# A change to a kernel

A Trainium2 kernel in raw Bass. Each change is traced through the code before it is run; then its result is given, and at the end why.

## The inputs

From the reference program:

~~~python
kernel_name = 'mk_seq_postln_d2_jaxref_r8_41e072'
~~~

The reference program's inputs, by name, type and shape:

~~~text
L0_attn_hidden_states: float32 [8, 256, 512]
L0_attn_q_a_w: float32 [512, 192]
L0_attn_q_a_norm_w: float32 [192]
L0_attn_q_b_w: float32 [192, 6144]
L0_attn_kv_a_w: float32 [512, 128]
L0_attn_kv_a_norm_w: float32 [64]
L0_attn_kv_b_w: float32 [64, 8192]
L0_attn_o_w: float32 [4096, 512]
L0_attn_idx_wq_w: float32 [512, 2048]
L0_attn_idx_wk_w: float32 [512, 128]
L0_attn_idx_weights_w: float32 [512, 16]
L0_ffn_gate_qweight: int32 [64, 1376]
L0_ffn_gate_scales: float16 [4, 1376]
L0_ffn_gate_zeros: int32 [4, 172]
L0_ffn_up_qweight: int32 [64, 1376]
L0_ffn_up_scales: float16 [4, 1376]
L0_ffn_up_zeros: int32 [4, 172]
L0_ffn_down_qweight: int32 [172, 512]
L0_ffn_down_scales: float16 [11, 512]
L0_ffn_down_zeros: int32 [11, 64]
L1_attn_Wq: float32 [512, 512]
L1_attn_Wk: float32 [128, 512]
L1_attn_Wv: float32 [128, 512]
L1_attn_Wo: float32 [512, 512]
L1_attn_bo: float32 [512]
L1_ffn_W: float32 [512, 512]
L1_ffn_lora_A: float32 [32, 512]
L1_ffn_lora_B: float32 [512, 32]
L1_ffn_magnitude: float32 [512]
~~~

## The kernel

This version passes the check below. Parts that the changes do not touch are left out, as marked.

~~~python
from contextlib import ExitStack
import numpy as np
import concourse.bass as bass
from concourse import mybir
F32 = mybir.dt.float32
F16 = mybir.dt.float16
BF16 = mybir.dt.bfloat16
I32 = mybir.dt.int32
F32R = mybir.dt.float32r
ALU = mybir.AluOpType
ACT = mybir.ActivationFunctionType
AX = mybir.AxisListType
P = 128
B, S, D = 8, 256, 512
TOK = B * S
NT = TOK // P
KT = D // P
H, NOPE, ROPE, VD = 32, 128, 64, 128
QR, KVR = 192, 64
IH, ID, TOPK = 16, 128, 128
A1N = QR + KVR + ROPE
HC = 4
NC = H // HC
N = NT * NC
QSCALE = float((NOPE + ROPE) ** -0.5)
FI = 1376
FM = -(-FI // P)
FLAST = FI - (FM - 1) * P
UNITS = 3 * FM
QUARTER = TOK // 4
KVH, G, HD = 8, 4, 16
R = 32
EPS = 1e-5
MASKED = -1.0e30
NOT_CAUSAL = -3.0e38
TAKEN = -3.4e38
ROUNDS = TOPK // 8
TOPK_STEPS = ROUNDS + 2
TABLES = 9 * 16
HALF = QR - P
AHEAD = 10
def pairs(ap, n):
    return ap.rearrange("p (h i two) -> p h i two", h=n, two=2)
def rows_of(ap):
    return ap.rearrange("(k p) n -> p k n", p=P)
def build(nc, a, out):
    ctx = ExitStack()
    with ctx:
        build_in(nc, ctx, a, out)
def build_in(nc, ctx, a, out):
    pe, act, dve, pool, sync = nc.tensor, nc.scalar, nc.vector, nc.gpsimd, nc.sync
    sems = {}
    def sem(name):
        if name not in sems:
            sems[name] = ctx.enter_context(nc.semaphore(name))
        return sems[name]
    def sb(stack, name, shape, dt=F32):
        return stack.enter_context(nc.sbuf_tensor(name, shape, dt))
    X = sb(ctx, "X", [P, NT, D])
    ident = sb(ctx, "ident", [P, P])
    PS = ctx.enter_context(nc.psum_tensor("PS", [P, 8, 512], F32))
    minus_half = sb(ctx, "minus_half", [P, 2])
    RING = 3
    qpack = [sb(ctx, f"qpack{i}", [P, 512], I32) for i in range(RING)]
    zrep = [sb(ctx, f"zrep{i}", [P, 512], F16) for i in range(RING)]
    gsc = [sb(ctx, f"gsc{i}", [P, 512], F16) for i in range(RING)]
    nib_par = sb(ctx, "nib_par", [P, 2], I32)
# ... lines 68 to 70 left out
    zeros_dram = nc.dram_tensor("zeros", (UNITS, 512), F16, kind="Internal").ap()
# ... lines 72 to 98 left out
    XT = [sb(idx, f"XT{i}", [P, KT, S]) for i in range(2)]
# ... lines 100 to 137 left out
    l1w = ExitStack()
    wo = sb(l1w, "wo", [P, KT, D])
    bo_b = sb(l1w, "bo_b", [P, D])
    Wf = sb(l1w, "Wf", [P, KT, D])
    ffn = ExitStack()
    sq = sb(ffn, "sq", [P, KT, D])
    la = sb(ffn, "la", [R, D])
    lb = sb(ffn, "lb", [R, D])
    mag = sb(ffn, "mag", [P, KT])
    ccol = sb(ffn, "ccol", [P, KT])
    cdiag = sb(ffn, "cdiag", [P, KT, P])
    ones = sb(ffn, "ones", [P, P])
    ints = sb(ffn, "ints", [P, 2 * FM, 512], F16)
    scales = sb(ffn, "scales", [P, 2 * FM, 512], F16)
    dints = sb(ffn, "dints", [P, 512], F16)
    Wd = sb(ffn, "Wd", [P, FM, D])
    nib = sb(ffn, "nib", [P, 512], I32)
    wtmp = [sb(ffn, f"wtmp{i}", [P, 512]) for i in range(2)]
    SLOTS = 3
    whi = [sb(ffn, f"whi{i}", [P, KT, P], F32R) for i in range(SLOTS)]
    wlo = [sb(ffn, f"wlo{i}", [P, KT, P], F32R) for i in range(SLOTS)]
    x1h = sb(ffn, "x1h", [P, KT, QUARTER], F32R)
    x1l = sb(ffn, "x1l", [P, KT, QUARTER], F32R)
    inter = sb(ffn, "inter", [P, FM, QUARTER])
    gate = [sb(ffn, f"gate{i}", [P, QUARTER]) for i in range(2)]
    y16 = [sb(ffn, f"y16{i}", [P, D], F16) for i in range(2)]
# ... lines 164 to 190 left out
    LB = 7
    MISC, QB, QTB, SB_, PTB, OB = 0, 1, 3, 4, 6, 7
    XB, WB, GB, UB, DB = 0, 1, 2, 4, 6
    TB2, PJ, GS, GT, GY, OUT = 0, 1, 2, 4, 6, 7
    ORDER = (0, 2, 1, 3)
    def norm_number(stage, t):
        return NT * stage + t if stage < 2 else 2 * NT + 2 * t + stage - 2
    def index_done(eng):
# ... lines 199 to 201 left out
        eng.wait_ge(sem("latT"), NT)
        eng.wait_ge(sem("idx_acc"), IH * B)
        eng.wait_ge(sem("lrstd"), NT)
        eng.wait_ge(sem("zeros"), 16)
    def attention_done(eng):
        eng.wait_ge(sem("oproj"), N)
        eng.wait_ge(sem("attn_normed"), NT)
        eng.wait_ge(sem("pT"), N)
        eng.wait_ge(sem("oT"), N)
        eng.wait_ge(sem("prob"), N)
    def ffn_done(eng):
        eng.wait_ge(sem("ffn_normed"), NT)
        eng.wait_ge(sem("down"), NT)
        eng.wait_ge(sem("weight"), FM)
        eng.wait_ge(sem("Wf"), 1)
    def tensor_index():
        pe.wait_ge(sem("wk_i"), 32)
# ... lines 219 to 396 left out
                    misc_free = (sem("acc"), i - 2)
# ... lines 398 to 402 left out
    def tensor_ffn():
        def x1_transpose(t):
            if t >= 2:
                pe.wait_ge(sem("x1T"), t - 1)
            if t == 9:
                pe.wait_ge(sem("Wf"), 1)
            for k in range(KT):
                m = pe.transpose(PS[:, XB + t % 2, k * P:(k + 1) * P], X[:, t, k * P:(k + 1) * P], ident[:])
            m.then_inc(sem("x1T_ps"), 1)
        def gate_up(q, m):
            s = q * FM + m
            if m == 0:
                pe.wait_ge(sem("x1T"), 4 * q + 4)
            for kind, bk in ((0, GB), (1, UB)):
                v = 2 * s + kind
                pe.wait_ge(sem("wlo"), v + 1)
                hi, lo = whi[v % SLOTS], wlo[v % SLOTS]
                for k in range(KT):
                    pe.matmul(PS[:, bk + s % 2, :], hi[:, k, :], x1h[:, k, :], start=(k == 0), stop=False)
                    pe.matmul(PS[:, bk + s % 2, :], lo[:, k, :], x1h[:, k, :], start=False, stop=False)
                    ins = pe.matmul(PS[:, bk + s % 2, :], hi[:, k, :], x1l[:, k, :], start=False, stop=(k == KT - 1))
                ins.then_inc(sem("gu"), 1)
        def down(t):
            if t % 4 == 0:
                pe.wait_ge(sem("inter"), FM * (t // 4 + 1))
            if t >= 2:
                pe.wait_ge(sem("y16"), t - 1)
            if t == 0:
                pe.wait_ge(sem("weight"), FM)
            for m in range(FM):
                M = P if m < FM - 1 else FLAST
                ins = pe.matmul(PS[:, DB + t % 2, :], inter[0:M, m, (t % 4) * P:(t % 4 + 1) * P], Wd[0:M, m, :],
                                start=(m == 0), stop=(m == FM - 1))
            ins.then_inc(sem("down"), 1)
        def lora_product(k):
            if k == 0:
                pe.wait_ge(sem("lora"), 64)
                pe.wait_ge(sem("x1T"), 8)
            else:
                pe.wait_ge(sem("effW"), k)
            pe.matmul(PS[:, WB, :], la[:, k * P:(k + 1) * P], lb[:], start=True, stop=True).then_inc(sem("BA"), 1)
        def norm_total():
            pe.wait_ge(sem("effW"), KT)
            pe.wait_ge(sem("effW2"), KT)
            pe.wait_ge(sem("ones"), 1)
            for j in range(KT):
                for k in range(KT):
                    m = pe.matmul(PS[:, WB, j:j + 1], sq[:, k, j * P:(j + 1) * P], ones[:, 0:1],
                                  start=(k == 0), stop=(k == KT - 1))
            m.then_inc(sem("adapt_ps"), 1)
        def norm_spread():
            pe.wait_ge(sem("cdiag"), KT)
            for j in range(KT):
                m = pe.matmul(PS[:, WB, j * P:(j + 1) * P], ones[:], cdiag[:, j, :], start=True, stop=True)
            m.then_inc(sem("adapt_ps"), 1)
        for t in range(4):
            x1_transpose(t)
        for q in range(4):
            for m in range(FM):
                gate_up(q, m)
                if q == 1:
                    if m < 2:
                        lora_product(m)
                    elif m == 2:
                        lora_product(2)
                        lora_product(3)
                    elif m == 7:
                        norm_total()
                    elif m == 9:
                        norm_spread()
            for t in range(4 * q, 4 * q + 4):
                if t + 4 < NT:
                    x1_transpose(t + 4)
                down(t)
# ... lines 477 to 549 left out
                          start=True, stop=True).then_inc(sem("gs"), 1)
# ... lines 551 to 591 left out
                    pe.wait_ge(sem("l1w"), 32)
# ... lines 593 to 652 left out
        for part in range(2):
# ... lines 654 to 738 left out
        def attended(i):
            act.wait_ge(sem("pv"), i + 1)
            act.activation(oTh[i % 2][:], PS[:, OB, 0:2 * P].rearrange("p (a n) -> p a n", a=2),
                           ACT.Copy).then_inc(sem("oTh"), 1)
# ... lines 743 to 764 left out
    def scalar_ffn():
        def x1_transposed(t):
            q = t // 4
            act.wait_ge(sem("x1T_ps"), t + 1)
            bank = PS[:, XB + t % 2, :].rearrange("p (k n) -> p k n", k=KT)
            act.activation(x1h[:, :, (t % 4) * P:(t % 4 + 1) * P], bank, ACT.Copy).then_inc(sem("x1h"), 1)
        def weight(v):
            if v >= 8 * FM:
                return
            if v >= SLOTS and v % 2 == 0:
                act.wait_ge(sem("gu"), v - SLOTS + 1)
            act.wait_ge(sem("wtmp"), v + 1)
            act.activation(whi[v % SLOTS][:], wtmp[v % 2][:].rearrange("p (k n) -> p k n", k=KT),
                           ACT.Copy).then_inc(sem("whi"), 1)
        def gate_up(s):
            act.wait_ge(sem("gu"), 2 * s + 1)
            act.activation(gate[s % 2][:], PS[:, GB + s % 2, :], ACT.Silu).then_inc(sem("silu"), 1)
            weight(2 * s + SLOTS)
            weight(2 * s + 1 + SLOTS)
        def lora_square(k):
            act.wait_ge(sem("effW"), k + 1)
            act.activation(sq[:, k, :], Wf[:, k, :], ACT.Square).then_inc(sem("effW2"), 1)
        def down(t):
            act.wait_ge(sem("down"), t + 1)
            if t >= 2:
                act.wait_ge(sem("ffn_added"), t - 1)
            act.activation(y16[t % 2][:], PS[:, DB + t % 2, :], ACT.Copy).then_inc(sem("y16"), 1)
        for v in range(2):
            weight(v)
        for t in range(4):
            x1_transposed(t)
        weight(2)
        for q in range(4):
            for m in range(FM):
                gate_up(q * FM + m)
                if q == 1 and 3 <= m < 7:
                    lora_square(m - 3)
            for t in range(4 * q, 4 * q + 4):
                if t + 4 < NT:
                    x1_transposed(t + 4)
                down(t)
        ffn_done(act)
    def scalar_gqa():
        def transposed(name, t, dst):
            act.wait_ge(sem(name + "_ps"), t + 1)
            act.activation(dst, PS[:, TB2, :].rearrange("p (k n) -> p k n", k=KT), ACT.Copy).then_inc(sem(name), 1)
# ... lines 811 to 876 left out
    def settle(ins):
        settled[0] += 1
        ins.then_inc(sem("vector_settled"), 1)
        dve.wait_ge(sem("vector_settled"), settled[0])
# ... lines 881 to 893 left out
        acc = accs[b % 2][:]
# ... lines 895 to 907 left out
    def vector_layer_norm(stage, t, bank, tag):
        n = norm_number(stage, t)
        k = n % 4
        x = X[:, t, :]
        dve.tensor_tensor(x, x, bank, ALU.add).then_inc(sem(tag + "_added"), 1)
        if stage >= 2 and t >= 2:
            dve.wait_ge(sem(tag + "_normed"), t - 1)
        elif stage >= 2:
            dve.wait_ge(sem("ffn_normed"), NT - 3 + n % 4)
        elif t >= 4:
            dve.wait_ge(sem(tag + "_normed"), t - 3)
        elif stage == 1:
            dve.wait_ge(sem("attn_normed"), NT - 3 + t)
        dve.wait_ge(sem(tag + "_added"), t + 1)
        settle(dve.bn_stats(stat[:, k, :], x))
        settle(dve.bn_aggr(mv[:, k, :], stat[:, k, :]))
        dve.tensor_scalar(stat[:, k, 0:1], mv[:, k, 1:2], EPS, None, ALU.add).then_inc(sem("ln_var"), 1)
# ... lines 925 to 1047 left out
            dve.tensor_tensor(X[:, t, :], X[:, t, :], PS[:, MISC, :], ALU.add).then_inc(sem("acc"), 1)
# ... lines 1049 to 1083 left out
    order = [u for m in range(FM) for u in (m, FM + m)] + [2 * FM + m for m in range(FM)]
    dequants = [[] for _ in range(4 * FM)]
    for n in range(5, UNITS):
        dequants[(n - 5) // 3].append(n)
    def vector_ffn():
        def x1_transposed(t):
            dve.wait_ge(sem("x1h"), t + 1)
            bank = PS[:, XB + t % 2, :].rearrange("p (k n) -> p k n", k=KT)
            cols = slice((t % 4) * P, (t % 4 + 1) * P)
            dve.tensor_tensor(x1l[:, :, cols], bank, x1h[:, :, cols].bitcast(F32), ALU.subtract).then_inc(sem("x1T"), 1)
        def dequant(n):
            u, i = order[n], n % RING
            dve.wait_ge(sem(f"unit{i}"), 32 * (n // RING + 1))
            if n >= 1:
                dve.wait_ge(sem("diff"), n)
            if u > 2 * FM:
                dve.wait_ge(sem("weight"), u - 2 * FM)
            settle(dve.tensor_scalar(nib[:], qpack[i][:], nib_par[:, 0:1], nib_par[:, 1:2], ALU.bitwise_and,
                                     ALU.logical_shift_right))
            dst = dints[:] if u >= 2 * FM else ints[:, u, :]
            dve.tensor_tensor(dst, nib[:], zrep[i][:], ALU.subtract).then_inc(sem("diff"), 1)
        def weight(v):
            if v >= 8 * FM:
                return
            dve.wait_ge(sem("whi"), v + 1)
            dve.tensor_tensor(wlo[v % SLOTS][:], wtmp[v % 2][:].rearrange("p (k n) -> p k n", k=KT),
                              whi[v % SLOTS][:].bitcast(F32), ALU.subtract).then_inc(sem("wlo"), 1)
        def gate_up(s):
            weight(2 * s + SLOTS)
            dve.wait_ge(sem("silu"), s + 1)
            dve.wait_ge(sem("gu"), 2 * s + 2)
            if s % FM == 0 and s:
                dve.wait_ge(sem("down"), 4 * (s // FM))
            dve.tensor_tensor(inter[:, s % FM, :], gate[s % 2][:], PS[:, UB + s % 2, :], ALU.mult).then_inc(sem("inter"), 1)
            weight(2 * s + 1 + SLOTS)
        def lora_product(k):
            dve.wait_ge(sem("BA"), k + 1)
            dve.tensor_tensor(Wf[:, k, :], Wf[:, k, :], PS[:, WB, :], ALU.add).then_inc(sem("effW"), 1)
        def norm_root():
            dve.wait_ge(sem("adapt_ps"), 1)
            dve.tensor_copy(ccol[:], PS[:, WB, 0:KT]).then_inc(sem("ccol"), 1)
        def norm_spread():
            dve.wait_ge(sem("ccol_p"), 2)
            for j in range(KT):
                dve.tensor_scalar(cdiag[:, j, :], ident[:], ccol[:, j:j + 1], None, ALU.mult).then_inc(sem("cdiag"), 1)
        def norm_scale():
            dve.wait_ge(sem("adapt_ps"), 2)
            dve.tensor_tensor(Wf[:], Wf[:], PS[:, WB, :].unsqueeze(1).broadcast_to([P, KT, D]),
                              ALU.mult).then_inc(sem("Wf"), 1)
        def down(t):
            dve.wait_ge(sem("y16"), t + 1)
            vector_layer_norm(1, t, y16[t % 2][:], "ffn")
        for n in range(5):
            dequant(n)
            if n < SLOTS:
                weight(n)
            if n == 1:
                for t in range(4):
                    x1_transposed(t)
        for q in range(4):
            for m in range(FM):
                for n in dequants[q * FM + m]:
                    dequant(n)
                gate_up(q * FM + m)
                if q == 1:
                    if m < 2:
                        lora_product(m)
                    elif m == 2:
                        lora_product(2)
                        lora_product(3)
                    elif m == 8:
                        norm_root()
                    elif m == 9:
                        norm_spread()
                    elif m == 10:
                        norm_scale()
            for t in range(4 * q, 4 * q + 4):
                if t + 4 < NT:
                    x1_transposed(t + 4)
                down(t)
# ... lines 1164 to 1197 left out
                dve.wait_ge(sem("gs"), 2 * i + a_ + 1)
# ... lines 1199 to 1268 left out
    def gpsimd_rstd(n):
        pool.wait_ge(sem("ln_var"), n + 1)
        pool.tensor_tensor(rstd[:, n % 4, :], stat[:, n % 4, 0:1], minus_half[:, 0:1], ALU.pow).then_inc(sem("ln_rstd"), 1)
    def gpsimd_layer_norm(stage, t, tag):
        n = norm_number(stage, t)
        gpsimd_rstd(n)
        pool.wait_ge(sem("ln_rstd"), n + 1)
        pool.tensor_scalar(X[:, t, :], X[:, t, :], mv[:, n % 4, 0:1], rstd[:, n % 4, :], ALU.subtract,
                           ALU.mult).then_inc(sem(tag + "_normed"), 1)
# ... lines 1278 to 1302 left out
    def gpsimd_ffn():
        def weight(v):
            if v >= 8 * FM:
                return
            s, kind = divmod(v, 2)
            m = s % FM
            if s < FM:
                pool.wait_ge(sem("diff"), order.index(kind * FM + m) + 1)
                group = (m + 1).bit_length() - 1
                pool.wait_ge(sem(f"scale{group}"), 32 * min(2 ** group, FM + 1 - 2 ** group))
            if v >= 2:
                pool.wait_ge(sem("wlo"), v - 1)
            pool.tensor_tensor(wtmp[v % 2][:], ints[:, kind * FM + m, :], scales[:, kind * FM + m, :],
                               ALU.mult).then_inc(sem("wtmp"), 1)
        def dequant(n):
            if order[n] < 2 * FM:
                return
            pool.wait_ge(sem("diff"), n + 1)
            m = order[n] - 2 * FM
            pool.wait_ge(sem(f"gsc{n % RING}"), 16 * ((n - 2 * FM) // RING + 1))
            pool.tensor_tensor(Wd[:, m, :], dints[:], gsc[n % RING][:], ALU.mult).then_inc(sem("weight"), 1)
        for v in range(SLOTS):
            weight(v)
        for q in range(4):
            for m in range(FM):
                s = q * FM + m
                for n in dequants[s]:
                    dequant(n)
                weight(2 * s + SLOTS)
                weight(2 * s + 1 + SLOTS)
                if q == 1 and m == 0:
                    pool.memset(ones[:], 1.0).then_inc(sem("ones"), 1)
                if q == 1 and m == 8:
                    pool.wait_ge(sem("ccol"), 1)
                    pool.tensor_tensor(ccol[:], ccol[:], minus_half[:, 0:1].broadcast_to([P, KT]),
                                       ALU.pow).then_inc(sem("ccol_p"), 1)
                    pool.wait_ge(sem("ccol_p"), 1)
                    pool.tensor_tensor(ccol[:], ccol[:], mag[:], ALU.mult).then_inc(sem("ccol_p"), 1)
            for t in range(4 * q, 4 * q + 4):
                gpsimd_layer_norm(1, t, "ffn")
        ffn_done(pool)
# ... lines 1344 to 1350 left out
                pool.wait_ge(sem("l1w"), 32)
# ... lines 1352 to 1385 left out
        sync.dma_start(ident[:], a["ident"]).then_inc(sem("tables"), 16)
# ... lines 1387 to 1399 left out
        sync.dma_start(nib_par[:], a["nib_par"]).then_inc(sem("tables"), 16)
# ... lines 1401 to 1406 left out
                sync.dma_start(zraw[:], a["zrep"]).then_inc(sem("zraw"), 16)
# ... lines 1408 to 1417 left out
    def sync_ffn():
        def load_unit(n):
            v, i = order[n], n % RING
            sync.dma_start(qpack[i][:], a["qpack"][v]).then_inc(sem(f"unit{i}"), 16)
            sync.dma_start(zrep[i][:], zeros_dram[v].partition_broadcast(P)).then_inc(sem(f"unit{i}"), 16)
            if v >= 2 * FM:
                if n - RING >= 2 * FM:
                    sync.wait_ge(sem("weight"), n - RING - 2 * FM + 1)
                sync.dma_start(gsc[i][:], a["gsc"][v].partition_broadcast(P)).then_inc(sem(f"gsc{i}"), 16)
        def load_scales(n):
            if n < 2 * FM:
                m = n // 2
                group = (m + 1).bit_length() - 1
                sync.dma_start(scales[:, order[n], :], a["gsc"][order[n]].partition_broadcast(P)).then_inc(sem(f"scale{group}"), 16)
        def dequant(n):
            load_scales(n + 3)
            if n + RING < UNITS:
                sync.wait_ge(sem("diff"), n + 1)
                load_unit(n + RING)
# ... lines 1437 to 1439 left out
        for n in range(3):
            load_scales(n)
        for n in range(5):
            dequant(n)
        for s in range(2 * FM):
            for n in dequants[s]:
                dequant(n)
            if s == FM - 1:
                sync.dma_start(la[:], a["lora_A"]).then_inc(sem("lora"), 16)
                sync.dma_start(lb[:], a["lora_BT"]).then_inc(sem("lora"), 16)
                sync.dma_start(Wf[:], rows_of(a["ffnWT"])).then_inc(sem("lora"), 16)
                sync.dma_start(mag[:], a["mag"]).then_inc(sem("lora"), 16)
                sync.dma_start(wo[:], rows_of(a["woT"])).then_inc(sem("l1w"), 16)
                sync.dma_start(bo_b[:], a["bo"].partition_broadcast(P)).then_inc(sem("l1w"), 16)
# ... lines 1454 to 1464 left out
                sync.wait_ge(sem("gs"), 2 * (16 * (b - 1) + 7) + 2)
# ... lines 1466 to 1508 left out
def kernel(**inputs):
# ... lines 1510 to 1513 left out
    arrays = {}
# ... lines 1515 to 1546 left out
    def units(name, down):
        qw, zw, sc = (g[f"L0_ffn_{name}_{w}"] for w in ("qweight", "zeros", "scales"))
        qw, zw = np.repeat(qw, 8, axis=0), np.repeat(zw, 8, axis=1)
        if down:
            qw = np.pad(qw, ((0, FM * P - FI), (0, 0)))
            return qw.reshape(FM, P, D), zw, sc
        pad = ((0, 0), (0, FM * P - FI))
        qw, zw, sc = (np.pad(w, pad) for w in (qw, zw, sc))
        qw = qw.reshape(KT, P, FM, P).transpose(2, 1, 0, 3).reshape(FM, P, 512)
        zw, sc = (w.reshape(KT, FM, P).transpose(1, 0, 2).reshape(FM, 512) for w in (zw, sc))
        return qw, zw, sc
    parts = [units("gate", False), units("up", False), units("down", True)]
    for n, name in enumerate(("qpack", "zrep", "gsc")):
        arrays[name] = np.concatenate([p[n] for p in parts], axis=0)
    wq = g["L1_attn_Wq"].T.reshape(D, KVH, G, HD).transpose(0, 2, 1, 3).reshape(D, D)
# ... lines 1562 to 1570 left out
    for name, arr in arrays.items():
        arr = np.ascontiguousarray(arr)
        feeds["in_" + name] = arr
        args[name] = nc.dram_tensor("in_" + name, arr.shape, mybir.dt.from_np(arr.dtype), kind="ExternalInput").ap()
    out = nc.dram_tensor("out_x", (TOK, D), F32, kind="ExternalOutput").ap()
# ... lines 1576 to 1579 left out
~~~

## The check

Each version is built for the chip and then run in the instruction-level simulator with its race detector on. The run must end, and the outputs must be finite and agree with the reference within bounds. A version can fail by a data race, a semaphore race, a deadlock, NaN or inf, wrong values, a read of memory that it has not written, or a refusal by the build. The simulator fills memory that was never written with NaN and refuses most reads of bytes that still belong to an earlier tile.

## Change 1, to the kernel above

~~~diff
--- before.py
+++ after.py
@@ -39,6 +39,7 @@
 TABLES = 9 * 16
 HALF = QR - P
 AHEAD = 10
+ADAPT = FM + 1
 def pairs(ap, n):
     return ap.rearrange("p (h i two) -> p h i two", h=n, two=2)
 def rows_of(ap):
@@ -61,9 +62,10 @@
     PS = ctx.enter_context(nc.psum_tensor("PS", [P, 8, 512], F32))
     minus_half = sb(ctx, "minus_half", [P, 2])
     RING = 3
-    qpack = [sb(ctx, f"qpack{i}", [P, 512], I32) for i in range(RING)]
-    zrep = [sb(ctx, f"zrep{i}", [P, 512], F16) for i in range(RING)]
-    gsc = [sb(ctx, f"gsc{i}", [P, 512], F16) for i in range(RING)]
+    packed = sb(ctx, "packed", [P, 3 * 512 + 6 * 256])
+    qpack = [packed[:, 512 * i:512 * i + 512].bitcast(I32) for i in range(RING)]
+    zrep = [packed[:, 1536 + 256 * i:1792 + 256 * i].bitcast(F16) for i in range(RING)]
+    gsc = [packed[:, 2304 + 256 * i:2560 + 256 * i].bitcast(F16) for i in range(RING)]
     nib_par = sb(ctx, "nib_par", [P, 2], I32)
     stat = sb(ctx, "stat", [P, 4, 6])
     mv = sb(ctx, "mv", [P, 4, 2])
@@ -140,26 +142,30 @@
     bo_b = sb(l1w, "bo_b", [P, D])
     Wf = sb(l1w, "Wf", [P, KT, D])
     ffn = ExitStack()
-    sq = sb(ffn, "sq", [P, KT, D])
+    sq = packed[:, 0:KT * D].rearrange("p (k n) -> p k n", k=KT)
     la = sb(ffn, "la", [R, D])
     lb = sb(ffn, "lb", [R, D])
     mag = sb(ffn, "mag", [P, KT])
     ccol = sb(ffn, "ccol", [P, KT])
     cdiag = sb(ffn, "cdiag", [P, KT, P])
     ones = sb(ffn, "ones", [P, P])
-    ints = sb(ffn, "ints", [P, 2 * FM, 512], F16)
-    scales = sb(ffn, "scales", [P, 2 * FM, 512], F16)
+    ints = sb(ffn, "ints", [P, 2, FM, KT, P], F32R)
+    gs16 = sb(ffn, "gs16", [P, 2, FM, KT], F16)
+    gs = sb(ffn, "gs", [P, 2, FM, KT])
     dints = sb(ffn, "dints", [P, 512], F16)
-    Wd = sb(ffn, "Wd", [P, FM, D])
+    wtmp = sb(ffn, "wtmp", [P, D])
+    Wdh = sb(ffn, "Wdh", [P, FM, D], F32R)
+    Wdl = sb(ffn, "Wdl", [P, FM, D], F32R)
     nib = sb(ffn, "nib", [P, 512], I32)
-    wtmp = [sb(ffn, f"wtmp{i}", [P, 512]) for i in range(2)]
-    SLOTS = 3
-    whi = [sb(ffn, f"whi{i}", [P, KT, P], F32R) for i in range(SLOTS)]
-    wlo = [sb(ffn, f"wlo{i}", [P, KT, P], F32R) for i in range(SLOTS)]
     x1h = sb(ffn, "x1h", [P, KT, QUARTER], F32R)
     x1l = sb(ffn, "x1l", [P, KT, QUARTER], F32R)
-    inter = sb(ffn, "inter", [P, FM, QUARTER])
-    gate = [sb(ffn, f"gate{i}", [P, QUARTER]) for i in range(2)]
+    part = [[sb(ffn, f"part{kind}{i}", [P, QUARTER]) for i in range(2)] for kind in range(2)]
+    gate = sb(ffn, "gate", [P, QUARTER])
+    up = sb(ffn, "up", [P, QUARTER])
+    inter = sb(ffn, "inter", [P, QUARTER])
+    HELD = 3
+    inth = [sb(ffn, f"inth{i}", [P, QUARTER], F32R) for i in range(HELD)]
+    intl = [sb(ffn, f"intl{i}", [P, QUARTER], F32R) for i in range(HELD)]
     y16 = [sb(ffn, f"y16{i}", [P, D], F16) for i in range(2)]
     ffn.close()
     gqa = ExitStack()
@@ -190,7 +196,7 @@
     l1w.close()
     LB = 7
     MISC, QB, QTB, SB_, PTB, OB = 0, 1, 3, 4, 6, 7
-    XB, WB, GB, UB, DB = 0, 1, 2, 4, 6
+    YB, DB = 0, 4
     TB2, PJ, GS, GT, GY, OUT = 0, 1, 2, 4, 6, 7
     ORDER = (0, 2, 1, 3)
     def norm_number(stage, t):
@@ -203,6 +209,12 @@
         eng.wait_ge(sem("idx_acc"), IH * B)
         eng.wait_ge(sem("lrstd"), NT)
         eng.wait_ge(sem("zeros"), 16)
+    def held_free(eng, s):
+        q, m = divmod(s - HELD, FM)
+        if m == FM - 1:
+            eng.wait_ge(sem("down"), 4 * q + 4)
+        else:
+            eng.wait_ge(sem("down_part"), (FM - 1) * q + m + 1)
     def attention_done(eng):
         eng.wait_ge(sem("oproj"), N)
         eng.wait_ge(sem("attn_normed"), NT)
@@ -212,7 +224,6 @@
     def ffn_done(eng):
         eng.wait_ge(sem("ffn_normed"), NT)
         eng.wait_ge(sem("down"), NT)
-        eng.wait_ge(sem("weight"), FM)
         eng.wait_ge(sem("Wf"), 1)
     def tensor_index():
         pe.wait_ge(sem("wk_i"), 32)
@@ -402,78 +413,103 @@
         attention_done(pe)
     def tensor_ffn():
         def x1_transpose(t):
-            if t >= 2:
-                pe.wait_ge(sem("x1T"), t - 1)
-            if t == 9:
-                pe.wait_ge(sem("Wf"), 1)
+            if t >= 4 and t % 4 < 2:
+                pe.wait_ge(sem("y_act"), 4 * FM * (t // 4) - 1 + t % 4)
+            elif t >= 4:
+                pe.wait_ge(sem("y_dve"), 4 * FM * (t // 4) - 3 + t % 4)
             for k in range(KT):
-                m = pe.transpose(PS[:, XB + t % 2, k * P:(k + 1) * P], X[:, t, k * P:(k + 1) * P], ident[:])
+                m = pe.transpose(PS[:, YB + t % 4, k * P:(k + 1) * P], X[:, t, k * P:(k + 1) * P], ident[:])
             m.then_inc(sem("x1T_ps"), 1)
-        def gate_up(q, m):
-            s = q * FM + m
-            if m == 0:
-                pe.wait_ge(sem("x1T"), 4 * q + 4)
-            for kind, bk in ((0, GB), (1, UB)):
-                v = 2 * s + kind
-                pe.wait_ge(sem("wlo"), v + 1)
-                hi, lo = whi[v % SLOTS], wlo[v % SLOTS]
-                for k in range(KT):
-                    pe.matmul(PS[:, bk + s % 2, :], hi[:, k, :], x1h[:, k, :], start=(k == 0), stop=False)
-                    pe.matmul(PS[:, bk + s % 2, :], lo[:, k, :], x1h[:, k, :], start=False, stop=False)
-                    ins = pe.matmul(PS[:, bk + s % 2, :], hi[:, k, :], x1l[:, k, :], start=False, stop=(k == KT - 1))
-                ins.then_inc(sem("gu"), 1)
-        def down(t):
-            if t % 4 == 0:
-                pe.wait_ge(sem("inter"), FM * (t // 4 + 1))
-            if t >= 2:
-                pe.wait_ge(sem("y16"), t - 1)
-            if t == 0:
-                pe.wait_ge(sem("weight"), FM)
-            for m in range(FM):
-                M = P if m < FM - 1 else FLAST
-                ins = pe.matmul(PS[:, DB + t % 2, :], inter[0:M, m, (t % 4) * P:(t % 4 + 1) * P], Wd[0:M, m, :],
-                                start=(m == 0), stop=(m == FM - 1))
-            ins.then_inc(sem("down"), 1)
+        def products(s, kind):
+            q, m = divmod(s, FM)
+            v = 2 * s + kind
+            if q == 0:
+                pe.wait_ge(sem("diff"), unit_at[(kind, m)] + 1)
+            for k in range(KT):
+                if m == 0 and kind == 0:
+                    pe.wait_ge(sem("x1T"), 4 * q + 4)
+                elif k < 2:
+                    pe.wait_ge(sem("y_act"), 2 * v - 1 + k)
+                else:
+                    pe.wait_ge(sem("y_dve"), 2 * v - 3 + k)
+                if s == ADAPT + 1 and kind == 0:
+                    pe.wait_ge(sem("effW"), k + 1)
+                if s == ADAPT + 7 and kind == 0 and k == 0:
+                    pe.wait_ge(sem("ccol"), 1)
+                if s == ADAPT + 9 and kind == 0 and k == 0:
+                    pe.wait_ge(sem("Wf"), 1)
+                pe.matmul(PS[:, YB + k, :], ints[:, kind, m, k, :], x1h[:, k, :], start=True, stop=False)
+                pe.matmul(PS[:, YB + k, :], ints[:, kind, m, k, :], x1l[:, k, :], start=False,
+                          stop=True).then_inc(sem("y"), 1)
+        def down(s, half):
+            q, m = divmod(s, FM)
+            M = P if m < FM - 1 else FLAST
+            if half == 0:
+                pe.wait_ge(sem("inter_lo"), s + 1)
+                if q == 0:
+                    pe.wait_ge(sem("weight_lo"), m + 1)
+            for i in (2 * half, 2 * half + 1):
+                cols = slice(i * P, (i + 1) * P)
+                if m == 0 and q >= 1:
+                    pe.wait_ge(sem("y16"), 4 * (q - 1) + i + 1)
+                bank = PS[:, DB + i, :]
+                pe.matmul(bank, inth[s % HELD][0:M, cols], Wdh[0:M, m, :], start=(m == 0), stop=False)
+                pe.matmul(bank, inth[s % HELD][0:M, cols], Wdl[0:M, m, :], start=False, stop=False)
+                ins = pe.matmul(bank, intl[s % HELD][0:M, cols], Wdh[0:M, m, :], start=False, stop=(m == FM - 1))
+                if m == FM - 1:
+                    ins.then_inc(sem("down"), 1)
+                elif half == 1 and i == 3:
+                    ins.then_inc(sem("down_part"), 1)
         def lora_product(k):
+            if k < 2:
+                pe.wait_ge(sem("y_act"), 4 * ADAPT + 3 + k)
+            else:
+                pe.wait_ge(sem("y_dve"), 4 * ADAPT + 1 + k)
             if k == 0:
                 pe.wait_ge(sem("lora"), 64)
-                pe.wait_ge(sem("x1T"), 8)
-            else:
-                pe.wait_ge(sem("effW"), k)
-            pe.matmul(PS[:, WB, :], la[:, k * P:(k + 1) * P], lb[:], start=True, stop=True).then_inc(sem("BA"), 1)
+            pe.matmul(PS[:, YB + k, :], la[:, k * P:(k + 1) * P], lb[:], start=True, stop=True).then_inc(sem("BA"), 1)
         def norm_total():
-            pe.wait_ge(sem("effW"), KT)
             pe.wait_ge(sem("effW2"), KT)
             pe.wait_ge(sem("ones"), 1)
+            pe.wait_ge(sem("y_act"), 4 * (ADAPT + 6) + 3)
             for j in range(KT):
                 for k in range(KT):
-                    m = pe.matmul(PS[:, WB, j:j + 1], sq[:, k, j * P:(j + 1) * P], ones[:, 0:1],
+                    m = pe.matmul(PS[:, YB, j:j + 1], sq[:, k, j * P:(j + 1) * P], ones[:, 0:1],
                                   start=(k == 0), stop=(k == KT - 1))
             m.then_inc(sem("adapt_ps"), 1)
         def norm_spread():
             pe.wait_ge(sem("cdiag"), KT)
+            pe.wait_ge(sem("y_act"), 4 * (ADAPT + 8) + 3)
             for j in range(KT):
-                m = pe.matmul(PS[:, WB, j * P:(j + 1) * P], ones[:], cdiag[:, j, :], start=True, stop=True)
+                m = pe.matmul(PS[:, YB, j * P:(j + 1) * P], ones[:], cdiag[:, j, :], start=True, stop=True)
             m.then_inc(sem("adapt_ps"), 1)
         for t in range(4):
             x1_transpose(t)
         for q in range(4):
             for m in range(FM):
-                gate_up(q, m)
-                if q == 1:
-                    if m < 2:
-                        lora_product(m)
-                    elif m == 2:
-                        lora_product(2)
-                        lora_product(3)
-                    elif m == 7:
-                        norm_total()
-                    elif m == 9:
-                        norm_spread()
-            for t in range(4 * q, 4 * q + 4):
-                if t + 4 < NT:
-                    x1_transpose(t + 4)
-                down(t)
+                s = q * FM + m
+                late = s - 1 if m == 0 else s - 2
+                if q and m == 0:
+                    for t in range(4 * q, 4 * q + 4):
+                        x1_transpose(t)
+                    down(s - 2, 0)
+                    down(s - 2, 1)
+                products(s, 0)
+                if late >= 0 and not (q and m == 1) and not (q == 0 and m < 2):
+                    down(late, 0)
+                products(s, 1)
+                if late >= 0 and not (q and m == 1) and not (q == 0 and m < 2):
+                    down(late, 1)
+                if s == ADAPT:
+                    for k in range(KT):
+                        lora_product(k)
+                elif s == ADAPT + 6:
+                    norm_total()
+                elif s == ADAPT + 8:
+                    norm_spread()
+        for s in (4 * FM - 2, 4 * FM - 1):
+            down(s, 0)
+            down(s, 1)
         ffn_done(pe)
     def tensor_gqa():
         misc_free = [None]
@@ -764,45 +800,64 @@
         attention_done(act)
     def scalar_ffn():
         def x1_transposed(t):
-            q = t // 4
             act.wait_ge(sem("x1T_ps"), t + 1)
-            bank = PS[:, XB + t % 2, :].rearrange("p (k n) -> p k n", k=KT)
+            bank = PS[:, YB + t % 4, :].rearrange("p (k n) -> p k n", k=KT)
             act.activation(x1h[:, :, (t % 4) * P:(t % 4 + 1) * P], bank, ACT.Copy).then_inc(sem("x1h"), 1)
-        def weight(v):
-            if v >= 8 * FM:
-                return
-            if v >= SLOTS and v % 2 == 0:
-                act.wait_ge(sem("gu"), v - SLOTS + 1)
-            act.wait_ge(sem("wtmp"), v + 1)
-            act.activation(whi[v % SLOTS][:], wtmp[v % 2][:].rearrange("p (k n) -> p k n", k=KT),
-                           ACT.Copy).then_inc(sem("whi"), 1)
-        def gate_up(s):
-            act.wait_ge(sem("gu"), 2 * s + 1)
-            act.activation(gate[s % 2][:], PS[:, GB + s % 2, :], ACT.Silu).then_inc(sem("silu"), 1)
-            weight(2 * s + SLOTS)
-            weight(2 * s + 1 + SLOTS)
+        def weight_hi(m):
+            act.wait_ge(sem("weight"), m + 1)
+            act.activation(Wdh[:, m, :], wtmp[:], ACT.Copy).then_inc(sem("weight_hi"), 1)
+        def scaled(s, kind):
+            m, v = s % FM, 2 * s + kind
+            for k in range(2):
+                act.wait_ge(sem("y"), 4 * v + k + 1)
+                if k == 0 and v >= 2:
+                    act.wait_ge(sem("summed"), v - 1)
+                act.activation(part[kind][k][:], PS[:, YB + k, :], ACT.Copy,
+                               scale=gs[:, kind, m, k:k + 1]).then_inc(sem("y_act"), 1)
+        def silu(s):
+            act.wait_ge(sem("summed"), 2 * s + 1)
+            act.activation(gate[:], gate[:], ACT.Silu).then_inc(sem("silu"), 1)
+        def inter_hi(s):
+            act.wait_ge(sem("inter"), s + 1)
+            if s >= HELD:
+                held_free(act, s)
+            act.activation(inth[s % HELD][:], inter[:], ACT.Copy).then_inc(sem("inter_hi"), 1)
         def lora_square(k):
             act.wait_ge(sem("effW"), k + 1)
+            if k == 0:
+                act.wait_ge(sem("diff"), UNITS)
+                act.wait_ge(sem("weight"), FM)
             act.activation(sq[:, k, :], Wf[:, k, :], ACT.Square).then_inc(sem("effW2"), 1)
-        def down(t):
+        def y_half(t):
             act.wait_ge(sem("down"), t + 1)
             if t >= 2:
                 act.wait_ge(sem("ffn_added"), t - 1)
-            act.activation(y16[t % 2][:], PS[:, DB + t % 2, :], ACT.Copy).then_inc(sem("y16"), 1)
-        for v in range(2):
-            weight(v)
+            act.activation(y16[t % 2][:], PS[:, DB + t % 4, :], ACT.Copy).then_inc(sem("y16"), 1)
         for t in range(4):
             x1_transposed(t)
-        weight(2)
+        act.wait_ge(sem("gs"), 1)
         for q in range(4):
             for m in range(FM):
-                gate_up(q * FM + m)
-                if q == 1 and 3 <= m < 7:
-                    lora_square(m - 3)
-            for t in range(4 * q, 4 * q + 4):
-                if t + 4 < NT:
-                    x1_transposed(t + 4)
-                down(t)
+                s = q * FM + m
+                if q and m == 0:
+                    inter_hi(s - 1)
+                    for t in range(4 * q, 4 * q + 4):
+                        x1_transposed(t)
+                scaled(s, 0)
+                if m:
+                    inter_hi(s - 1)
+                if q and m == 1:
+                    for t in range(4 * q - 4, 4 * q):
+                        y_half(t)
+                scaled(s, 1)
+                if q == 0:
+                    weight_hi(m)
+                silu(s)
+                if ADAPT < s <= ADAPT + KT:
+                    lora_square(s - ADAPT - 1)
+        inter_hi(4 * FM - 1)
+        for t in range(12, 16):
+            y_half(t)
         ffn_done(act)
     def scalar_gqa():
         def transposed(name, t, dst):
@@ -1081,86 +1136,92 @@
             if 2 <= i < N + 2:
                 attended(i - 2)
         attention_done(dve)
-    order = [u for m in range(FM) for u in (m, FM + m)] + [2 * FM + m for m in range(FM)]
-    dequants = [[] for _ in range(4 * FM)]
-    for n in range(5, UNITS):
-        dequants[(n - 5) // 3].append(n)
+    order = [u for m in range(FM) for u in (m, FM + m, 2 * FM + m)]
+    unit_at = {divmod(u, FM): n for n, u in enumerate(order)}
     def vector_ffn():
         def x1_transposed(t):
             dve.wait_ge(sem("x1h"), t + 1)
-            bank = PS[:, XB + t % 2, :].rearrange("p (k n) -> p k n", k=KT)
+            bank = PS[:, YB + t % 4, :].rearrange("p (k n) -> p k n", k=KT)
             cols = slice((t % 4) * P, (t % 4 + 1) * P)
             dve.tensor_tensor(x1l[:, :, cols], bank, x1h[:, :, cols].bitcast(F32), ALU.subtract).then_inc(sem("x1T"), 1)
         def dequant(n):
-            u, i = order[n], n % RING
+            (kind, m), i = divmod(order[n], FM), n % RING
             dve.wait_ge(sem(f"unit{i}"), 32 * (n // RING + 1))
             if n >= 1:
                 dve.wait_ge(sem("diff"), n)
-            if u > 2 * FM:
-                dve.wait_ge(sem("weight"), u - 2 * FM)
-            settle(dve.tensor_scalar(nib[:], qpack[i][:], nib_par[:, 0:1], nib_par[:, 1:2], ALU.bitwise_and,
+            if kind == 2 and m:
+                dve.wait_ge(sem("weight"), m)
+            settle(dve.tensor_scalar(nib[:], qpack[i], nib_par[:, 0:1], nib_par[:, 1:2], ALU.bitwise_and,
                                      ALU.logical_shift_right))
-            dst = dints[:] if u >= 2 * FM else ints[:, u, :]
-            dve.tensor_tensor(dst, nib[:], zrep[i][:], ALU.subtract).then_inc(sem("diff"), 1)
-        def weight(v):
-            if v >= 8 * FM:
-                return
-            dve.wait_ge(sem("whi"), v + 1)
-            dve.tensor_tensor(wlo[v % SLOTS][:], wtmp[v % 2][:].rearrange("p (k n) -> p k n", k=KT),
-                              whi[v % SLOTS][:].bitcast(F32), ALU.subtract).then_inc(sem("wlo"), 1)
-        def gate_up(s):
-            weight(2 * s + SLOTS)
-            dve.wait_ge(sem("silu"), s + 1)
-            dve.wait_ge(sem("gu"), 2 * s + 2)
-            if s % FM == 0 and s:
-                dve.wait_ge(sem("down"), 4 * (s // FM))
-            dve.tensor_tensor(inter[:, s % FM, :], gate[s % 2][:], PS[:, UB + s % 2, :], ALU.mult).then_inc(sem("inter"), 1)
-            weight(2 * s + 1 + SLOTS)
+            dst = dints[:] if kind == 2 else ints[:, kind, m, :, :].rearrange("p k n -> p (k n)")
+            dve.tensor_tensor(dst, nib[:], zrep[i], ALU.subtract).then_inc(sem("diff"), 1)
+        def scaled(s, kind):
+            m, v = s % FM, 2 * s + kind
+            for k in range(2, KT):
+                acc = part[kind][k - 2][:]
+                dve.wait_ge(sem("y"), 4 * v + k + 1)
+                dve.wait_ge(sem("y_act"), 2 * v + k - 1)
+                dve.scalar_tensor_tensor(acc, PS[:, YB + k, :], gs[:, kind, m, k:k + 1], acc, ALU.mult,
+                                         ALU.add).then_inc(sem("y_dve"), 1)
+        def inter_lo(s):
+            dve.wait_ge(sem("inter_hi"), s + 1)
+            dve.tensor_tensor(intl[s % HELD][:], inter[:], inth[s % HELD][:].bitcast(F32),
+                              ALU.subtract).then_inc(sem("inter_lo"), 1)
         def lora_product(k):
             dve.wait_ge(sem("BA"), k + 1)
-            dve.tensor_tensor(Wf[:, k, :], Wf[:, k, :], PS[:, WB, :], ALU.add).then_inc(sem("effW"), 1)
+            dve.tensor_tensor(Wf[:, k, :], Wf[:, k, :], PS[:, YB + k, :], ALU.add).then_inc(sem("effW"), 1)
         def norm_root():
             dve.wait_ge(sem("adapt_ps"), 1)
-            dve.tensor_copy(ccol[:], PS[:, WB, 0:KT]).then_inc(sem("ccol"), 1)
+            dve.tensor_copy(ccol[:], PS[:, YB, 0:KT]).then_inc(sem("ccol"), 1)
         def norm_spread():
             dve.wait_ge(sem("ccol_p"), 2)
             for j in range(KT):
                 dve.tensor_scalar(cdiag[:, j, :], ident[:], ccol[:, j:j + 1], None, ALU.mult).then_inc(sem("cdiag"), 1)
         def norm_scale():
             dve.wait_ge(sem("adapt_ps"), 2)
-            dve.tensor_tensor(Wf[:], Wf[:], PS[:, WB, :].unsqueeze(1).broadcast_to([P, KT, D]),
+            dve.tensor_tensor(Wf[:], Wf[:], PS[:, YB, :].unsqueeze(1).broadcast_to([P, KT, D]),
                               ALU.mult).then_inc(sem("Wf"), 1)
-        def down(t):
+        def norm(t):
             dve.wait_ge(sem("y16"), t + 1)
             vector_layer_norm(1, t, y16[t % 2][:], "ffn")
-        for n in range(5):
-            dequant(n)
-            if n < SLOTS:
-                weight(n)
-            if n == 1:
-                for t in range(4):
-                    x1_transposed(t)
+        dve.wait_ge(sem("gs16"), 16)
+        dve.tensor_copy(gs[:], gs16[:]).then_inc(sem("gs"), 1)
+        dequant(0)
+        dequant(1)
+        for t in range(4):
+            x1_transposed(t)
+        dequant(2)
         for q in range(4):
             for m in range(FM):
-                for n in dequants[q * FM + m]:
-                    dequant(n)
-                gate_up(q * FM + m)
-                if q == 1:
-                    if m < 2:
-                        lora_product(m)
-                    elif m == 2:
-                        lora_product(2)
-                        lora_product(3)
-                    elif m == 8:
-                        norm_root()
-                    elif m == 9:
-                        norm_spread()
-                    elif m == 10:
-                        norm_scale()
-            for t in range(4 * q, 4 * q + 4):
-                if t + 4 < NT:
-                    x1_transposed(t + 4)
-                down(t)
+                s = q * FM + m
+                if q and m == 0:
+                    inter_lo(s - 1)
+                    for t in range(4 * q, 4 * q + 4):
+                        x1_transposed(t)
+                if q == 0 and m + 1 < FM:
+                    dequant(3 * m + 3)
+                scaled(s, 0)
+                if q == 0 and m + 1 < FM:
+                    dequant(3 * m + 4)
+                if m:
+                    inter_lo(s - 1)
+                scaled(s, 1)
+                if q == 0 and m + 1 < FM:
+                    dequant(3 * m + 5)
+                if q and 1 <= m <= 4:
+                    norm(4 * q - 5 + m)
+                if s == ADAPT:
+                    for k in range(KT):
+                        lora_product(k)
+                elif s == ADAPT + 6:
+                    norm_root()
+                elif s == ADAPT + 7:
+                    norm_spread()
+                elif s == ADAPT + 8:
+                    norm_scale()
+        inter_lo(4 * FM - 1)
+        for t in range(12, 16):
+            norm(t)
         ffn_done(dve)
     def vector_gqa():
         def k_parts(b, bank):
@@ -1301,45 +1362,46 @@
                 gpsimd_rstd(i - 3 - (NC - 1) * NT)
         attention_done(pool)
     def gpsimd_ffn():
-        def weight(v):
-            if v >= 8 * FM:
-                return
-            s, kind = divmod(v, 2)
-            m = s % FM
-            if s < FM:
-                pool.wait_ge(sem("diff"), order.index(kind * FM + m) + 1)
-                group = (m + 1).bit_length() - 1
-                pool.wait_ge(sem(f"scale{group}"), 32 * min(2 ** group, FM + 1 - 2 ** group))
-            if v >= 2:
-                pool.wait_ge(sem("wlo"), v - 1)
-            pool.tensor_tensor(wtmp[v % 2][:], ints[:, kind * FM + m, :], scales[:, kind * FM + m, :],
-                               ALU.mult).then_inc(sem("wtmp"), 1)
-        def dequant(n):
-            if order[n] < 2 * FM:
-                return
+        def weight(m):
+            n = unit_at[(2, m)]
             pool.wait_ge(sem("diff"), n + 1)
-            m = order[n] - 2 * FM
-            pool.wait_ge(sem(f"gsc{n % RING}"), 16 * ((n - 2 * FM) // RING + 1))
-            pool.tensor_tensor(Wd[:, m, :], dints[:], gsc[n % RING][:], ALU.mult).then_inc(sem("weight"), 1)
-        for v in range(SLOTS):
-            weight(v)
+            pool.wait_ge(sem(f"gsc{n % RING}"), 16 * (m + 1))
+            if m:
+                pool.wait_ge(sem("weight_lo"), m)
+            pool.tensor_tensor(wtmp[:], dints[:], gsc[n % RING], ALU.mult).then_inc(sem("weight"), 1)
+            pool.wait_ge(sem("weight_hi"), m + 1)
+            pool.tensor_tensor(Wdl[:, m, :], wtmp[:], Wdh[:, m, :].bitcast(F32), ALU.subtract).then_inc(sem("weight_lo"), 1)
+        def summed(s, kind):
+            pool.wait_ge(sem("y_dve"), 4 * s + 2 * kind + 2)
+            if s and not kind:
+                pool.wait_ge(sem("inter"), s)
+            pool.tensor_tensor((gate, up)[kind][:], part[kind][0][:], part[kind][1][:], ALU.add).then_inc(sem("summed"), 1)
+        def inter_product(s):
+            pool.wait_ge(sem("silu"), s + 1)
+            pool.wait_ge(sem("summed"), 2 * s + 2)
+            if s:
+                pool.wait_ge(sem("inter_lo"), s)
+            pool.tensor_tensor(inter[:], gate[:], up[:], ALU.mult).then_inc(sem("inter"), 1)
         for q in range(4):
             for m in range(FM):
                 s = q * FM + m
-                for n in dequants[s]:
-                    dequant(n)
-                weight(2 * s + SLOTS)
-                weight(2 * s + 1 + SLOTS)
-                if q == 1 and m == 0:
+                summed(s, 0)
+                summed(s, 1)
+                inter_product(s)
+                if q == 0:
+                    weight(m)
+                if q and 1 <= m <= 4:
+                    gpsimd_layer_norm(1, 4 * q - 5 + m, "ffn")
+                if s == ADAPT:
                     pool.memset(ones[:], 1.0).then_inc(sem("ones"), 1)
-                if q == 1 and m == 8:
+                if s == ADAPT + 6:
                     pool.wait_ge(sem("ccol"), 1)
                     pool.tensor_tensor(ccol[:], ccol[:], minus_half[:, 0:1].broadcast_to([P, KT]),
                                        ALU.pow).then_inc(sem("ccol_p"), 1)
                     pool.wait_ge(sem("ccol_p"), 1)
                     pool.tensor_tensor(ccol[:], ccol[:], mag[:], ALU.mult).then_inc(sem("ccol_p"), 1)
-            for t in range(4 * q, 4 * q + 4):
-                gpsimd_layer_norm(1, t, "ffn")
+        for t in range(12, 16):
+            gpsimd_layer_norm(1, t, "ffn")
         ffn_done(pool)
     def gpsimd_gqa():
         for i in range(3):
@@ -1418,39 +1480,25 @@
     def sync_ffn():
         def load_unit(n):
             v, i = order[n], n % RING
-            sync.dma_start(qpack[i][:], a["qpack"][v]).then_inc(sem(f"unit{i}"), 16)
-            sync.dma_start(zrep[i][:], zeros_dram[v].partition_broadcast(P)).then_inc(sem(f"unit{i}"), 16)
+            sync.dma_start(qpack[i], a["qpack"][v]).then_inc(sem(f"unit{i}"), 16)
+            sync.dma_start(zrep[i], zeros_dram[v].partition_broadcast(P)).then_inc(sem(f"unit{i}"), 16)
             if v >= 2 * FM:
-                if n - RING >= 2 * FM:
-                    sync.wait_ge(sem("weight"), n - RING - 2 * FM + 1)
-                sync.dma_start(gsc[i][:], a["gsc"][v].partition_broadcast(P)).then_inc(sem(f"gsc{i}"), 16)
-        def load_scales(n):
-            if n < 2 * FM:
-                m = n // 2
-                group = (m + 1).bit_length() - 1
-                sync.dma_start(scales[:, order[n], :], a["gsc"][order[n]].partition_broadcast(P)).then_inc(sem(f"scale{group}"), 16)
-        def dequant(n):
-            load_scales(n + 3)
-            if n + RING < UNITS:
-                sync.wait_ge(sem("diff"), n + 1)
-                load_unit(n + RING)
+                if v > 2 * FM:
+                    sync.wait_ge(sem("weight"), v - 2 * FM)
+                sync.dma_start(gsc[i], a["gsc"][v - 2 * FM].partition_broadcast(P)).then_inc(sem(f"gsc{i}"), 16)
         for n in range(RING):
             load_unit(n)
         attention_done(sync)
-        for n in range(3):
-            load_scales(n)
-        for n in range(5):
-            dequant(n)
-        for s in range(2 * FM):
-            for n in dequants[s]:
-                dequant(n)
-            if s == FM - 1:
-                sync.dma_start(la[:], a["lora_A"]).then_inc(sem("lora"), 16)
-                sync.dma_start(lb[:], a["lora_BT"]).then_inc(sem("lora"), 16)
-                sync.dma_start(Wf[:], rows_of(a["ffnWT"])).then_inc(sem("lora"), 16)
-                sync.dma_start(mag[:], a["mag"]).then_inc(sem("lora"), 16)
-                sync.dma_start(wo[:], rows_of(a["woT"])).then_inc(sem("l1w"), 16)
-                sync.dma_start(bo_b[:], a["bo"].partition_broadcast(P)).then_inc(sem("l1w"), 16)
+        sync.dma_start(gs16[:], a["gs16"]).then_inc(sem("gs16"), 16)
+        for n in range(RING, UNITS):
+            sync.wait_ge(sem("diff"), n - RING + 1)
+            load_unit(n)
+        sync.dma_start(la[:], a["lora_A"]).then_inc(sem("lora"), 16)
+        sync.dma_start(lb[:], a["lora_BT"]).then_inc(sem("lora"), 16)
+        sync.dma_start(Wf[:], rows_of(a["ffnWT"])).then_inc(sem("lora"), 16)
+        sync.dma_start(mag[:], a["mag"]).then_inc(sem("lora"), 16)
+        sync.dma_start(wo[:], rows_of(a["woT"])).then_inc(sem("l1w"), 16)
+        sync.dma_start(bo_b[:], a["bo"].partition_broadcast(P)).then_inc(sem("l1w"), 16)
         ffn_done(sync)
     def sync_gqa():
         def stack_parts(name, b, hi, lo, dst, first, second, third):
@@ -1553,11 +1601,13 @@
         pad = ((0, 0), (0, FM * P - FI))
         qw, zw, sc = (np.pad(w, pad) for w in (qw, zw, sc))
         qw = qw.reshape(KT, P, FM, P).transpose(2, 1, 0, 3).reshape(FM, P, 512)
-        zw, sc = (w.reshape(KT, FM, P).transpose(1, 0, 2).reshape(FM, 512) for w in (zw, sc))
-        return qw, zw, sc
+        zw = zw.reshape(KT, FM, P).transpose(1, 0, 2).reshape(FM, 512)
+        return qw, zw, sc.reshape(KT, FM, P).transpose(2, 1, 0)
     parts = [units("gate", False), units("up", False), units("down", True)]
-    for n, name in enumerate(("qpack", "zrep", "gsc")):
+    for n, name in enumerate(("qpack", "zrep")):
         arrays[name] = np.concatenate([p[n] for p in parts], axis=0)
+    arrays["gs16"] = np.stack([p[2] for p in parts[:2]], axis=1)
+    arrays["gsc"] = parts[2][2]
     wq = g["L1_attn_Wq"].T.reshape(D, KVH, G, HD).transpose(0, 2, 1, 3).reshape(D, D)
     arrays["wqkv"] = np.concatenate([wq, g["L1_attn_Wk"].T, g["L1_attn_Wv"].T], axis=1)
     arrays["woT"] = g["L1_attn_Wo"].T
~~~

### Trace

1. The diff in order.
 - `ADAPT = FM + 1`. FI = 1376, so FM = 11, FLAST = 96, ADAPT = 12, UNITS = 33.
 - `qpack`, `zrep` and `gsc` become slices of one tensor `packed` of 3072 words. `sq` becomes words 0:2048 of it.
 - `ints` becomes F32R [P,2,11,4,128]. `scales`, `Wd`, `whi`, `wlo` leave. `gs16`, `gs`, `Wdh`, `Wdl`, one `wtmp`, `part`, `gate`, `up`, one `inter`, and three each of `inth`/`intl` enter.
 - PSUM banks: YB = 0..3 for products, DB = 4..7 for down. `held_free` is new, and `ffn_done` drops the weight wait.
 - Tensor: `products`, split `down`, moved adapter work. Semaphores `y`, `y_act`, `y_dve`, `down_part`, `inter_lo`, `weight_lo`.
 - Scalar: `weight_hi`, `scaled`, `silu`, `inter_hi`, `y_half`.
 - Vector: `order` interleaved, `scaled`, `inter_lo`, `norm`, plus a `gs` conversion incrementing `sem("gs")`.
 - Pool: `weight`, `summed`, `inter_product`. Sync: per-unit loads, `gs16`. Host: `gs16` and `gsc` arrays.

2. Space and layout. In bytes per partition: `ints` and `scales` together stay at 45056. `Wdh`+`Wdl` add 22528, `wtmp` −2048, `whi`/`wlo` −12288, `inter` −20480, `part` +8192, `gate` −2048, `up` +2048, `inth`/`intl` +12288, `sq` −8192. That sums to 0, and `gs16`+`gs` add 528. The growth is small. In `packed`, qpack is 0:1536, zrep 1536:2304, gsc 2304:3072. The slices are disjoint and the bitcasts have 512 elements each.

3. Does `sq` overwrite live units? It covers qpack and all of zrep. `lora_square(0)` waits `diff` >= 33, the last read of both, so the overlay is closed there.

4. Operand legality. `scalar_tensor_tensor` takes one tensor from PSUM (`PS[:, YB + k, :]`) and `acc` from SBUF, with a [P,1] scalar. The Trainium skill allows one PSUM tensor input. All four start at partition 0. Pool's operands (`part`, `gate`, `up`, `wtmp`, `Wdh`) are all SBUF. Matmul outputs are 512 fp32, one bank. Host shape: each gate/up scale array is (P, 11, 4), stacked on axis 1 to (P, 2, 11, 4), matching `gs16`.

5. Product banks. For v = 1, k = 0, PE waits `y_act` >= 1, the Scalar read of bank 0 for v = 0; for k = 2 it waits `y_dve` >= 1. For v = 25: k = 0 waits 49, and each v gives two counts, so v = 24 k = 0 is count 49. Right. At t = 4 the transpose waits `y_act` >= 43, which is v = 21 k = 0; t = 6 waits `y_dve` >= 43. The transposes' banks are free.

6. First trip, s = 0, start-up. Vector: `gs`, dequant(0), dequant(1), four transposed tiles, dequant(2) (kind 2, m = 0, no weight wait). `diff` is 3. Scalar: four tiles, then `gs` >= 1. PE: transposes, then `products(0, 0)` with `diff` >= 1 and `x1T` >= 4, then `products(0, 1)` with `diff` >= 2. Everything so far can proceed.

7. Scalar at s = 0: `scaled(0, 0)` and `scaled(0, 1)` wait `y` 1, 2, 5, 6 only, since v < 2. Vector's `scaled(0, 0)` follows dequant(3), which needs only unit 3, reloaded after `diff` >= 1. dequant(4) needs `diff` >= 2 likewise. So `y_dve` reaches 4. Pool's `summed(0, 0)` waits `y_dve` >= 2, `summed(0, 1)` waits 4. Both run and `summed` is 2.

8. What does Scalar do next? The loop body is
 `scaled(s, 1)`; `if q == 0: weight_hi(m)`; `silu(s)`.
 `weight_hi(0)` begins `act.wait_ge(sem("weight"), m + 1)`, so it waits `weight` >= 1. `silu(0)`, the only increment of `silu`, stands behind it on the same queue.
 Who raises `weight`? Only Pool's `weight(m)`: `pool.tensor_tensor(wtmp[:], dints[:], gsc[n % RING], ALU.mult).then_inc(sem("weight"), 1)`. Pool's loop body is `summed(s, 0)`, `summed(s, 1)`, `inter_product(s)`, then `if q == 0: weight(m)`. `inter_product(0)` begins `pool.wait_ge(sem("silu"), s + 1)`, so it waits `silu` >= 1.

9. Can either wait be met another way? `silu` is incremented nowhere else in the changed feed-forward code, and its old increment in the old `gate_up` is gone. The old `weight` increment in Pool's `dequant` is gone too. No `weight(0)` call precedes Pool's loop, and Scalar has no `silu` before its `weight_hi`. Each queue executes its waits in program order, so no timing avoids the circle: Scalar holds at `weight` >= 1 with `silu` = 0, Pool holds at `silu` >= 1 with `weight` = 0. The others then stop too: Vector at dequant(5), which waits `weight` >= 1, Sync in `load_unit(5)`, which also waits `weight` >= 1, and PE on later products. This is a cycle.

10. Remaining places: the y halves. At s = 12 (q = 1, m = 1) Scalar issues `scaled(12, 0)`, `inter_hi(11)`, then `y_half(0..3)` before `scaled(12, 1)`. `y_half(2)` waits `ffn_added` >= 1. That comes from Vector's `norm(0)`, placed after Vector's `scaled(12, 1)`, whose k = 2 waits `y_act` >= 2·25 + 1 = 51. Scalar has given 50 by then. This is a second circular wait, independent of the first.

11. `sem("gs")`. `tensor_gqa` increments the same name, and Vector waits `dve.wait_ge(sem("gs"), 2 * i + a_ + 1)` there. The new Vector increment makes the count one too high, so each such wait would pass one score product early. `sync.wait_ge(sem("gs"), ...)` shifts too. The result would be an unordered PSUM access in the second layer, but only if execution reached it.

12. Held slots and adapter. `held_free` for s = 3 wants `down_part` >= 1; for s = 13 it wants `down` >= 4; for s = 14 it wants 11. These match 10 parts per quarter. Adapter banks: `lora_product` k = 0 waits 51, k = 2 waits `y_dve` 51, each the v = 25 read of its own bank. The reuse at s = 13 waits `effW`, at s = 19 `ccol`, at s = 21 `Wf`. No fault here.

13. Does a race precede the stop at s = 0? The preloads into `packed` touch disjoint slices; each reload waits `diff`. In s = 0 Scalar's writes to `part` and Pool's to `gate` and `up` are first writes in this phase, Vector's in-place writes to `part` wait `y_act`, and bank reuse is guarded as in step 5. The hidden lines of the attention phase are unchanged by the diff. Nothing printed fails sooner.

14. Ranking: the `weight`/`silu` cycle at s = 0 is certain on every schedule and comes first. The `y16` cycle at s = 12 and the `gs` count in the second layer lie behind it. The forecast is that the run stops early in the feed-forward phase with Scalar and Pool waiting on each other.

Verdict before the run: it deadlocks (chance of passing: 2 in 100).

### Result

The version deadlocked.

~~~text
DeadlockException: Deadlock detected!
simulate(): machine quiescent with 26 timeline(s) still parked — deadlock:
  core 0 I-12691: parked on SemWait { wait: SyncWait { sync_type: semaphore, id: 215, ant_name: Some("weight"), wait_mode: sem_ge_imm, wait_value: Some(1), wait_reg: None }, receive_overhead_ns: 8 }
  core 0 I-17764: parked on SemWait { wait: SyncWait { sync_type: semaphore, id: 215, ant_name: Some("weight"), wait_mode: sem_ge_imm, wait_value: Some(1), wait_reg: None }, receive_overhead_ns: 7 }
  core 0 I-20665: parked on SemWait { wait: SyncWait { sync_type: semaphore, id: 218, ant_name: Some("silu"), wait_mode: sem_ge_imm, wait_value: Some(1), wait_reg: None }, receive_overhead_ns: 8 }
  core 0 I-21482: parked on SemWait { wait: SyncWait { sync_type: semaphore, id: 215, ant_name: Some("weight"), wait_mode: sem_ge_imm, wait_value: Some(1), wait_reg: None }, receive_overhead_ns: 0 }
  core 0 I-6479: parked on SemWait { wait: SyncWait { sync_type: semaphore, id: 147, ant_name: Some("y_act"), wait_mode: sem_ge_imm, wait_value: Some(5), wait_reg: None }, receive_overhead_ns: 29 }
[cut]
~~~

## Trying a fix

Steps 8 and 9 found it: Scalar is parked on `weight` 1 before `silu(0)`, Pool on `silu` 1 before `weight(0)`. The cut message also shows PE's `y_act` 5. The repair puts `silu` first and also mends steps 10 (`y16`) and 11 (`gs`).

~~~diff
--- before.py
+++ after.py
@@ -836,5 +836,4 @@
         for t in range(4):
             x1_transposed(t)
-        act.wait_ge(sem("gs"), 1)
         for q in range(4):
             for m in range(FM):
@@ -848,10 +847,12 @@
                     inter_hi(s - 1)
                 if q and m == 1:
-                    for t in range(4 * q - 4, 4 * q):
-                        y_half(t)
+                    y_half(4 * q - 4)
+                    y_half(4 * q - 3)
                 scaled(s, 1)
+                silu(s)
                 if q == 0:
                     weight_hi(m)
-                silu(s)
+                if q and 1 <= m <= 2:
+                    y_half(4 * q - 3 + m)
                 if ADAPT < s <= ADAPT + KT:
                     lora_square(s - ADAPT - 1)
@@ -1186,5 +1187,5 @@
             vector_layer_norm(1, t, y16[t % 2][:], "ffn")
         dve.wait_ge(sem("gs16"), 16)
-        dve.tensor_copy(gs[:], gs16[:]).then_inc(sem("gs"), 1)
+        settle(dve.tensor_copy(gs[:], gs16[:]))
         dequant(0)
         dequant(1)
~~~

`silu(s)` now needs only `summed`, so Pool reaches `weight(m)`. `y_half(2)` and `y_half(3)` follow the `scaled` calls that Vector's `norm(0)` and `norm(1)` need, and PE wants `y16` 3 only after `products(13, 1)`. The settled `gs` copy precedes `diff` 1, hence `y` 1, and the second layer's `gs` count is clean. No space or semaphore is added. The risk is a race or a name clash in left-out lines, behind the first stop. Chance of passing: 82 in 100.

The patched version passed the check.

The run confirms that the three edits together pass; none was tested alone, and the patched version was not run on a chip. The patch cures the fault: Scalar's `silu(s)` no longer stands behind `weight_hi(m)`. It keeps the whole change, but `weight_hi(m)` now queues behind `silu(s)`, and `y_half` for the last two tiles of each of the first three quarters comes later.

## Why change 1 failed

The rule comes from the code: each program waits before the increment the other needs. Before the change, Pool alone made `Wd` and its feed-forward program had no `silu` wait, and Scalar's waited on `weight` only at its end, in `ffn_done`. A chip should hang on it too: the Trainium skill's page "Debugging Trainium Hangs" lists unsatisfiable semaphore waits as a cause of hangs.

The trace in hindsight. The forecast was right; steps 8 and 9 decided it. One side statement is false: step 3 says that `sq` covers all of zrep, but it is words 0:2048 of `packed` and zrep runs to 2304, so it covers `zrep[0]` and `zrep[1]` and not `zrep[2]`; the step's conclusion stands, because `diff` >= 33 follows the last read of all three.

The failing run stopped too early to test step 10 or step 11. The patched version removes both: `y_half(2)` and `y_half(3)` now stand behind `scaled(12, 1)` and `scaled(13, 1)`, and the `gs` copy counts on `vector_settled`. Its pass does not show that either would have failed alone. Step 11 rests on a partly left-out `tensor_gqa`. Step 9 speaks only of the feed-forward code; the `weight` and `silu` counts of left-out phases were not visible, and the message shows both still below 1.

To carry over. When a change reschedules work across in-order engine programs, list, for the first trip and for each trip whose body differs, what each program waits on before its own increment, and look for a circle of two or more programs in which each stands waiting ahead of the increment that the next one needs.
